# Low-rank projection, two-dimensional spectral filter and residual add over 16 batches

A Trainium2 kernel in raw Bass, and a series of changes to it. Each change is traced through the code, then its result is given.

The kernel takes 16 batches of 16 eight-row tiles through 20 slots of `xs`, which SP loads and stores. Per batch, TensorE projects 256 channels to 16 modes, transposes the tiles and runs a two-stage transform through `half` and `spec`; VectorE and TensorE turn the summed magnitudes into angular energy, from which VectorE takes peaks and a gain. The filtered spectrum is transformed back, expanded to 256 channels and added to the tile still in `xs`, while `stream` interleaves this tail of the old batch with the projection of the new one. ScalarE empties PSUM and computes squares and roots, VectorE folds, copies and adds, and GpSimd forms the third bf16 part of each row pair. The eight PSUM banks serve the stages in turn, and only semaphore waits, most with targets counted per batch by `Batch.at`, order the engines.

## The inputs

The reference program's inputs, by name, type and shape:

~~~text
x: float32 [16, 256, 128, 128]
L0_conv_w_in: float32 [16, 256]
L0_conv_w_out: float32 [256, 16]
~~~

## The kernel

This version passes the check below.

~~~python
from contextlib import ExitStack
import itertools
import math
import numpy as np
import concourse.bass as bass
from concourse import mybir
ALU = mybir.AluOpType
ACT = mybir.ActivationFunctionType
AX_X = mybir.AxisListType.X
F32 = mybir.dt.float32
BF16 = mybir.dt.bfloat16
FP8 = mybir.dt.float8e4
U32 = mybir.dt.uint32
P = 128
B, C, H, W = 16, 256, 128, 128
M = 16
NK = C // P
ROWS = 8
TILES = H // ROWS
SLOTS = 20
SPARE = SLOTS - TILES
GROUPS = 4
MG = M // GROUPS
HW_ = W // 2 + 1
NBINS = 180
BAND = 32
BANDS = P // BAND
PARTS = 3
WARM_BEFORE = {13: 8, 14: 8, 15: 20}
AHEAD = 2
LEAD = 1
STORES_AHEAD = 2
PHASES = 5
SLOT_TURNS = PHASES * TILES // SLOTS
UNITS = 2 * TILES
UROWS = ROWS // 2
PAIRS = TILES // 2
PAIR_AT = {2 * pair - 2: pair for pair in range(2, PAIRS)}
TERMS = [(0, 0), (1, 0), (2, 0), (0, 1), (1, 1), (2, 1), (0, 2), (1, 2)]
TERMS_OF = [(0, 3), (3, 6), (6, 8)]
HIGH_RATIO, ALPHA, BETA = 0.3, 1.2, 0.8
NEAR2 = 15.0 ** 2
FAR2 = 165.0 ** 2
NOT_A_PEAK = 2.0 ** -8
def spectrum_tables():
    kh = np.arange(H)
    kw = np.arange(HW_)
    wrap = lambda k: (k + 64) % 128 - 64
    y = np.stack([wrap(kh)[:, None] + 0 * kw, wrap(-kh)[:, None] + 0 * kw])
    x = np.stack([wrap(kw) + 0 * kh[:, None], wrap(-kw) + 0 * kh[:, None]])
    f = np.float32
    theta64 = np.arctan2(y.astype(np.float64), x.astype(np.float64))
    theta = (np.degrees(theta64 + math.pi) - 0.5).astype(f)
    high = np.sqrt((y * y + x * x).astype(f)) > f(HIGH_RATIO * 64)
    degrees = np.round(np.degrees(theta64 + math.pi) % 180.0, 9) % 180.0
    bins = np.clip(np.ceil(degrees) - 1, 0, NBINS - 1).astype(np.int64)
    bins = (bins + NBINS // 2) % NBINS
    bins[0][~high[0]] = -1
    bins[1][~high[1] | (x[0] == 0) | (x[0] == -64)] = -1
    assert abs(ALPHA - 1 - (1 - BETA)) < 1e-12
    swing = np.where(high[0], ALPHA - 1, 0.0).astype(f)
    to_columns = lambda a: np.ascontiguousarray(a.transpose(1, 0, 2))
    return to_columns(theta), to_columns(bins.astype(f)), swing
def place_table():
    n = np.arange(P)
    weight_part = np.array([w for w, _ in TERMS])[n // M]
    return np.concatenate([n[:, None] % M == np.arange(M), n[:, None] // M == np.arange(ROWS),
                           np.stack([-(weight_part > 0).astype(int), -(weight_part > 1).astype(int)], axis=1)],
                          axis=1).astype(np.float32)
def column_tiers():
    bins = spectrum_tables()[1]
    tiers = []
    for first, end in itertools.pairwise((0, 20, 31, 42, 53, HW_)):
        reached = bins[:, :, first:end]
        reached = reached[reached >= 0]
        lo, hi = (0, NBINS) if first == 0 else (int(reached.min()), int(reached.max()) + 1)
        tiers.append((first, end, lo, hi))
    return tiers
def transform_tables():
    n = np.arange(P)
    turn = 2 * math.pi / P
    cos = np.cos(turn * (np.outer(n, n) % P))
    sin = np.sin(turn * (np.outer(n, n) % P))
    fold_cos = np.cos(turn * (n[:64, None] + 0.5) * n)
    fold_sin = np.sin(turn * (n[:64, None] + 0.5) * n)
    re_rows = np.concatenate([2 * cos[1:64], cos[0:1]]) / P
    im_rows = np.concatenate([cos[64:65], -2 * sin[1:64]]) / P
    tables = {
        "cos_sin_cos_w": np.concatenate([cos[:, :HW_], -sin[:, :HW_], cos[:, :HW_]], axis=1) / P,
        "fold_re": np.concatenate([fold_cos, fold_sin]),
        "fold_im": np.concatenate([fold_cos, -fold_sin]),
        "back_h": np.concatenate([fold_cos.T, fold_sin.T], axis=1),
        "back_w": np.concatenate([re_rows, im_rows]),
        "sine_back_w": np.concatenate([im_rows[1:], im_rows[0:1], -re_rows[63:], -re_rows[:63]]),
        "late_sine_back_w": -np.concatenate([im_rows[1:], im_rows[0:1], -re_rows[63:], -re_rows[:63]]),
        "ident": np.eye(P),
        "gather": np.zeros((P, P)) + ((n % BAND < PARTS) * (1.0 / M / 4))[:, None],
    }
    ends = np.cumsum([a.shape[1] for a in tables.values()])
    places = {name: slice(int(end) - a.shape[1], int(end)) for (name, a), end in zip(tables.items(), ends)}
    return np.concatenate(list(tables.values()), axis=1).astype(np.float32), places
def spectral_filter(nc, x, w_in_t, w_out_t, mats, theta, bins, bin_numbers, swing, places, out):
    tiers = column_tiers()
    onehot_len = sum((end - first) * (hi - lo) for first, end, lo, hi in tiers)
    x_tiles = x.rearrange("b (k p) (t r) w -> b t p k (r w)", k=NK, r=ROWS)
    out_tiles = out.rearrange("b (k p) (t r) w -> b t p k (r w)", k=NK, r=ROWS)
    with ExitStack() as ctx:
        def sb(name, shape, dt=F32):
            return ctx.enter_context(nc.sbuf_tensor(name, shape, dt))
        def sem(name):
            return ctx.enter_context(nc.semaphore(name))
        xs = sb("x_slots", [P, SLOTS, NK, ROWS * W])
        mats_sb = sb("mats_sb", [P, mats.shape[1]])
        w_in_sb = sb("w_in_sb", [P, NK, BAND])
        w_terms = sb("w_terms", [P, C], BF16)
        pick = sb("pick", [P, PARTS, ROWS, len(TERMS) * M], FP8)
        theta_sb = sb("theta_sb", [P, 2, HW_])
        onehot_sb = sb("onehot_sb", [P, onehot_len], FP8)
        first_bins = sb("first_column_bins", [P, NBINS], BF16)
        by_tier, at = [], 0
        free_slots = xs[:, TILES:SLOTS].rearrange("p s k n -> p (s k n)")
        neg_onehot = free_slots.bitcast(BF16)[:, 0:onehot_len]
        for first, end, lo, hi in tiers:
            n = (end - first) * (hi - lo)
            by_tier.append([a[:, at:at + n].rearrange("p (k b) -> p k b", k=end - first)
                            for a in (onehot_sb[:], neg_onehot)])
            at += n
        tables_at = (SPARE - 1) * NK * ROWS * W
        bins_sb = free_slots[:, tables_at:tables_at + 2 * HW_].rearrange("p (s k) -> p s k", s=2)
        numbers_sb = free_slots[:, tables_at + 256:tables_at + 256 + NBINS]
        places_sb = free_slots[:, tables_at + 448:tables_at + 448 + M + ROWS + 2]
        w_out_8 = free_slots[:, tables_at + 512:tables_at + 512 + C]
        w_left = free_slots[:, tables_at + 768:tables_at + 768 + C]
        w_part = free_slots[:, tables_at + 1024:tables_at + 1024 + C // 2].bitcast(BF16)
        swing_sb = sb("swing_sb", [P, HW_])
        image = sb("image", [P, 2 * M * HW_])
        xt = image[:, 32:32 + M * H].rearrange("p (m h) -> p m h", m=M)
        half_done = image[:].rearrange("p (m c k) -> p m c k", m=M, c=2)
        late_rows = sb("late_rows", [P, M, ROWS])
        spectrum = sb("spectrum", [P, M, 2 * HW_])
        pc = sb("projected", [P, 2 * W])
        GW = MG * HW_
        room = sb("room", [P, 7 * GW])
        stack = [room[:, 256 + 256 * s:512 + 256 * s].bitcast(BF16) for s in range(2)]
        y_parts = [room[:, 768 + 384 * s:1152 + 384 * s].bitcast(BF16).rearrange("p (i n) -> p i n", i=PARTS)
                   for s in range(2)]
        y_rest = room[:, 1536:1792]
        parts = sb("magnitude_parts", [P, PARTS * HW_ + BAND - PARTS], BF16)
        energy = sb("energy", [P, NBINS + 2])
        gain = sb("gain", [P, HW_])
        small = sb("small", [P, 4])
        top = sb("top", [P, 8])
        top_at = sb("top_at", [P, 8], U32)
        matrix = {name: mats_sb[:, columns] for name, columns in transform_tables()[1].items()}
        turned = spectrum[:].rearrange("p m k -> p (m k)")[:, 0:H * M]
        by_mode = turned.rearrange("p (h m) -> p m h", m=M)
        squares = [room[:, g * 2 * GW:(g + 1) * 2 * GW].rearrange("p (c n) -> p c n", c=2) for g in range(2)]
        roots = [room[:, (4 + g) * GW:(5 + g) * GW] for g in range(2)]
        rest = room[:, HW_:2 * HW_]
        e_all = room[:, 0:182]
        smooth_a = room[:, 184:364]
        es = room[:, 368:550]
        level = room[:, 552:732]
        mask = room[:, 736:916]
        vals = room[:, 920:1100]
        dist = room[:, 1104:1364].rearrange("p (n s k) -> p n s k", n=2, s=2)
        near = room[:, 1368:1498].rearrange("p (s k) -> p s k", s=2)
        inside = room[:, 1500:1500 + HW_]
        both = room[:, 1632:1697]
        scaled = room[:, 1700:1765]
        ps = ctx.enter_context(nc.psum_tensor("ps", [P, 8, 512], F32))
        expanded = [ps[:, 2 * u:2 * u + 2, :] for u in range(2)]
        terms = [ps[:, 4 + 3 * s, :] for s in range(2)]
        pj = ps[:, 5, 0:2 * W]
        tr = ps[:, 5, 2 * W:4 * W].rearrange("p (r n) -> p r n", r=2)
        yp = ps[:, 6, 0:2 * W]
        half = [ps[:, 2 * g:2 * g + 2, 0:GW] for g in range(GROUPS)]
        back_h = [ps[:, g, :].rearrange("p (m n) -> p m n", m=MG) for g in range(GROUPS)]
        spec = [ps[:, 2 * g:2 * g + 2, 0:GW].rearrange("p c (m k) -> p c m k", m=MG) for g in range(GROUPS)]
        mag_sum = ps[:, 0, 0:HW_]
        e_bands = ps[:, 2, 0:NBINS]
        e_bcast = ps[:, 4, 0:NBINS + 2]
        tables_in = sem("tables_in")
        cleared = sem("cleared")
        x_loaded = [sem(f"x_loaded{s}") for s in range(SLOTS)]
        slot_free = [sem(f"slot_free{s}") for s in range(SLOTS)]
        projected = sem("projected_ready")
        pc_copied = sem("projected_copied")
        transposed = sem("transposed")
        xt_written = sem("projected_t_written")
        y_ready = sem("y_ready")
        y_high = sem("y_high")
        y_rested = sem("y_rested")
        y_middle = sem("y_middle")
        y_split = sem("y_split")
        picked = sem("picked")
        stacked = sem("stacked")
        ex_ready = sem("expanded_ready")
        added = sem("added")
        folded = sem("folded")
        u_ready = sem("u_ready")
        u_copied = sem("u_copied")
        z_ready = sem("z_ready")
        z_copied = sem("z_copied")
        squared = sem("squared")
        squares_added = sem("squares_added")
        rooted = sem("rooted")
        modes_summed = sem("modes_summed")
        parts_ready = sem("parts_ready")
        energy_ready = sem("energy_ready")
        energy_copied = sem("energy_copied")
        bcast_ready = sem("bcast_ready")
        gained = sem("gained")
        v_ready = sem("v_ready")
        v_copied = sem("v_copied")
        vec = sem("vector_step")
        N_TABLES = 7 + len(TERMS)
        class Batch:
            def __init__(self, first, turn=None):
                self.first, self.turn = first, turn
            def at(self, per_batch, n):
                count = per_batch * self.first + n
                return count if self.turn is None else count + self.turn * (PHASES * per_batch)
            def number(self):
                return self.at(1, 0)
            def slot(self, t):
                return (TILES * self.first + t) % SLOTS
            def uses(self, t):
                n = (TILES * self.first + t) // SLOTS
                return n if self.turn is None else n + self.turn * SLOT_TURNS
            def freed(self, t):
                return (self.uses(t) + (1 if self.slot(t) >= TILES else 0)) * 16
            def before(self):
                return Batch(self.first - 1, self.turn)
        def batches(eng, step):
            step(Batch(0))
            with eng.Fori(0, (B - 1) // PHASES) as turn:
                for phase in range(1, 1 + PHASES):
                    step(Batch(phase, turn))
        block = ctx.enter_context(nc.Block())
        @block.sync
        def _(sp):
            sp.wait_ge(cleared, 1)
            sp.dma_start(w_in_sb[:, :, 0:M], w_in_t.rearrange("(k p) m -> p k m", k=NK)).then_inc(tables_in, 16)
            sp.dma_start(mats_sb[:], mats).then_inc(tables_in, 16)
            def load(b, t):
                slot = b.slot(t)
                if b.turn is not None:
                    sp.wait_ge(slot_free[slot], b.freed(t))
                sp.dma_start(xs[:, slot], x_tiles[b.number(), t]).then_inc(x_loaded[slot], 16)
            def store(b, t):
                sp.wait_ge(added, b.at(UNITS, 2 * t + 2))
                slot = b.slot(t)
                sp.dma_start(out_tiles[b.number(), t], xs[:, slot]).then_inc(slot_free[slot], 16)
            def step(b):
                for t in range(TILES):
                    if b.first > 0 and t >= SPARE:
                        for stored in range(STORES_AHEAD if t == SPARE else 1):
                            store(b.before(), t - SPARE + stored + (0 if t == SPARE else STORES_AHEAD - 1))
                    load(b, t)
                    if b.turn is None and t == 0:
                        for term in range(len(TERMS)):
                            sp.dma_start(w_out_8[M * term:M * term + M, :], w_out_t).then_inc(tables_in, 16)
                        sp.dma_start(places_sb, places).then_inc(tables_in, 16)
                        sp.dma_start(theta_sb[:], theta).then_inc(tables_in, 16)
                        sp.dma_start(bins_sb, bins).then_inc(tables_in, 16)
                        sp.dma_start(numbers_sb, bin_numbers).then_inc(tables_in, 16)
                        sp.dma_start(swing_sb[:], swing).then_inc(tables_in, 16)
                if b.first > 0:
                    for t in range(TILES - SPARE - 1 + STORES_AHEAD, TILES):
                        store(b.before(), t)
            batches(sp, step)
            for t in range(TILES):
                store(Batch(B - 1), t)
            for slot in range(SLOTS):
                total = len(range(slot, B * TILES, SLOTS))
                sp.wait_ge(slot_free[slot], 16 * (total + (1 if slot >= TILES else 0)))
        @block.tensor
        def _(pe):
            def project(b, t):
                pe.wait_ge(x_loaded[b.slot(t)], (b.uses(t) + 1) * 16)
                if t >= 1:
                    pe.wait_ge(xt_written, b.at(TILES, t))
                for k in range(NK):
                    for j in range(BANDS):
                        rows = j if t < TILES // 2 else BANDS - 1 - j
                        mm = nc.tensor.matmul(pj[BAND * j:BAND * j + BAND, :], w_in_sb[:, k, :],
                                              xs[:, b.slot(t), k, 2 * W * rows:2 * W * rows + 2 * W],
                                              start=(k == 0), stop=(k == NK - 1),
                                              tile_position=(0, BAND * j), skip_group_check=True)
                mm.then_inc(projected, 1)
            def turn_tile(b, t):
                pe.wait_ge(pc_copied, b.at(TILES, t + 1))
                for r in range(2):
                    to = r if t < TILES // 2 else 1 - r
                    mm = nc.tensor.transpose(tr[:, to, :], pc[:, W * r:W * r + W], matrix["ident"])
                mm.then_inc(transposed, 1)
            def keep_warm(products, bank=6):
                for _ in range(products):
                    nc.tensor.matmul(ps[:, bank, 0:C], w_terms[:, 0:P], w_terms[:], start=True, stop=True,
                                     skip_group_check=True)
            def filter_rows(b, pair):
                if pair == 0:
                    pe.wait_ge(v_copied, b.at(GROUPS, GROUPS))
                else:
                    pe.wait_ge(y_rested, b.at(PAIRS, pair))
                for i in range(2):
                    t = 2 * pair + i
                    above = min(t, TILES - 1 - t)
                    for sine in range(2):
                        table = matrix["back_w" if not sine else "sine_back_w" if t < TILES // 2 else "late_sine_back_w"]
                        at = P * (TILES // 2 * sine + above)
                        mm = nc.tensor.matmul(yp[:, W * i:W * i + W], turned[:, at:at + P], table,
                                              start=(sine == 0), stop=(sine == 1), skip_group_check=True)
                mm.then_inc(y_ready, 1)
            def pick_terms(b, u):
                pair, i = divmod(u // 2, 2)
                for r in range(UROWS):
                    row = UROWS * (u % 2) + r
                    stands = row if u // 2 < TILES // 2 else ROWS - 1 - row
                    for part in range(PARTS):
                        mm = nc.tensor.matmul(terms[u % 2][:, W * r:W * r + W], pick[:, part, stands, :],
                                              y_parts[pair % 2][:, part, W * i:W * i + W],
                                              start=(part == 0), stop=(part == PARTS - 1), skip_group_check=True)
                mm.then_inc(picked, 1)
            def expand(b, u):
                pe.wait_ge(stacked, b.at(UNITS, u + 1))
                if u >= 2:
                    pe.wait_ge(added, b.at(UNITS, u - 1))
                if (u + 2) % 4 == 0 and u + 2 < UNITS:
                    pe.wait_ge(y_split, b.at(PAIRS, (u + 2) // 4 + 1))
                for k in range(NK):
                    mm = nc.tensor.matmul(expanded[u % 2][:, k, :], w_terms[:, P * k:P * k + P], stack[u % 2],
                                          start=True, stop=True, skip_group_check=True)
                mm.then_inc(ex_ready, 1)
            def stream(old, new):
                if old:
                    keep_warm(10, 7)
                    filter_rows(old, 0)
                    keep_warm(10, 7)
                    filter_rows(old, 1)
                    pe.wait_ge(y_split, old.at(PAIRS, 1))
                    keep_warm(1, 7)
                    pick_terms(old, 0)
                lead, ahead = (LEAD, AHEAD) if old else (0, 0)
                for s in range(max(TILES + lead, TILES + 1) if new else TILES + 1):
                    for u in (2 * s, 2 * s + 1):
                        if old and 1 <= u <= UNITS:
                            expand(old, u - 1)
                        if old and u + 1 < UNITS:
                            pick_terms(old, u + 1)
                        if u % 2 == 0 and old and s in PAIR_AT:
                            filter_rows(old, PAIR_AT[s])
                        if new and ahead <= s - lead < TILES:
                            if u % 2 == 0 and s - lead in WARM_BEFORE:
                                keep_warm(WARM_BEFORE[s - lead])
                            (turn_tile if u % 2 else project)(new, s - lead)
                if new:
                    keep_warm(6)
            def transform(b):
                pe.wait_ge(folded, b.at(TILES // 2, TILES // 2))
                if b.first > 0:
                    pe.wait_ge(added, b.at(UNITS, 0))
                for g in range(GROUPS):
                    for m in range(MG):
                        place = slice(2 * HW_ * (m % 2), 2 * HW_ * (m % 2) + 2 * HW_)
                        for d in range(2):
                            table = matrix["cos_sin_cos_w"][:, HW_ * d:HW_ * d + 2 * HW_]
                            mm = nc.tensor.matmul(half[g][64 * d:64 * d + 64, m // 2, place],
                                                  xt[:, MG * g + m, 64 * d:64 * d + 64], table,
                                                  start=True, stop=True, tile_position=(0, 64 * d),
                                                  skip_group_check=True)
                    mm.then_inc(u_ready, 1)
                for g in range(GROUPS):
                    pe.wait_ge(u_copied, b.at(GROUPS, g + 1))
                    for c, table in enumerate(("fold_re", "fold_im")):
                        mm = nc.tensor.matmul(spec[g][:, c], matrix[table], half_done[:, MG * g:MG * g + MG, c, :],
                                              start=True, stop=True, skip_group_check=True)
                    mm.then_inc(z_ready, 1)
            def sum_modes(b):
                pe.wait_ge(z_copied, b.at(2 * GROUPS, 2))
                for g in range(GROUPS):
                    pe.wait_ge(rooted, b.at(GROUPS, g + 1))
                    for m in range(MG):
                        mm = nc.tensor.matmul(mag_sum, matrix["ident"], roots[g % 2][:, HW_ * m:HW_ * m + HW_],
                                              start=(g == 0 and m == 0), stop=(g == GROUPS - 1 and m == MG - 1),
                                              skip_group_check=True)
                    mm.then_inc(modes_summed, 1)
            def sum_bins(b):
                if b.turn is None:
                    pe.wait_ge(slot_free[SLOTS - 1], 16)
                pe.wait_ge(parts_ready, b.at(1, 1))
                columns = [(first + i, lo, hi, table[:, i]) for (first, end, lo, hi), (table, _) in
                           zip(tiers, by_tier) for i in range(end - first)]
                for k, lo, hi, counts in columns:
                    j = k % BANDS
                    mm = nc.tensor.matmul(e_bands[BAND * j:BAND * j + BAND, lo:hi],
                                          parts[:, PARTS * k:PARTS * k + BAND],
                                          counts if k else first_bins[:],
                                          start=(k < BANDS), stop=(k >= HW_ - BANDS),
                                          tile_position=(0, BAND * j), skip_group_check=True)
                mm.then_inc(energy_ready, 1)
                pe.wait_ge(energy_copied, b.at(2, 2))
                nc.tensor.matmul(e_bcast, matrix["gather"], energy[:], start=True, stop=True).then_inc(bcast_ready, 1)
            def back(b):
                for g in range(GROUPS):
                    pe.wait_ge(gained, b.at(GROUPS, g + 1))
                    for m in range(MG):
                        mm = nc.tensor.matmul(back_h[g][:, m, :], spectrum[:, MG * g + m, 1:1 + P], matrix["back_h"],
                                              start=True, stop=True, skip_group_check=True)
                    mm.then_inc(v_ready, 1)
            def step(b):
                if b.first > 0:
                    for t in range(AHEAD):
                        project(b, t)
                        keep_warm(4)
                        turn_tile(b, t)
                        keep_warm(6)
                    keep_warm(12)
                    back(b.before())
                stream(b.before() if b.first > 0 else None, b)
                transform(b)
                sum_modes(b)
                keep_warm(8, 1)
                sum_bins(b)
            pe.wait_ge(cleared, 1)
            pe.wait_ge(tables_in, 16 * N_TABLES)
            batches(pe, step)
            back(Batch(B - 1))
            stream(Batch(B - 1), None)
        @block.scalar
        def _(act):
            def copy_projected(b, t):
                act.wait_ge(projected, b.at(TILES, t + 1))
                nc.scalar.copy(pc[:], pj).then_inc(pc_copied, 1)
            def write_turned(b, t):
                act.wait_ge(transposed, b.at(TILES, t + 1))
                if t > TILES // 2:
                    act.wait_ge(folded, b.at(TILES // 2, t - TILES // 2))
                to = xt[:, :, ROWS * t:ROWS * t + ROWS] if t < TILES // 2 else late_rows[:]
                rows = to.rearrange("p m (j r) -> p r j m", r=2)
                src = tr.rearrange("p r (j m) -> p r j m", j=BANDS)[:, :, :, 0:M]
                nc.scalar.copy(rows, src).then_inc(xt_written, 1)
            def high_part(b, pair):
                act.wait_ge(y_ready, b.at(PAIRS, pair + 1))
                if pair >= 2:
                    act.wait_ge(picked, b.at(UNITS, 4 * (pair - 1)))
                nc.scalar.copy(y_parts[pair % 2][:, 0, :], yp).then_inc(y_high, 1)
            def copy_terms(b, u):
                act.wait_ge(picked, b.at(UNITS, u + 1))
                if u >= 2:
                    act.wait_ge(ex_ready, b.at(UNITS, u - 1))
                nc.scalar.copy(stack[u % 2], terms[u % 2]).then_inc(stacked, 1)
            def stream(old, new):
                if old:
                    high_part(old, 0)
                    high_part(old, 1)
                    copy_terms(old, 0)
                lead, ahead = (LEAD, AHEAD) if old else (0, 0)
                for s in range(max(TILES + lead, TILES + 1) if new else TILES + 1):
                    for u in (2 * s, 2 * s + 1):
                        if old and u + 1 < UNITS:
                            copy_terms(old, u + 1)
                        if u % 2 == 0 and old and s in PAIR_AT:
                            high_part(old, PAIR_AT[s])
                        if new and ahead <= s - lead < TILES:
                            (write_turned if u % 2 else copy_projected)(new, s - lead)
            def transform(b):
                for g in range(GROUPS):
                    act.wait_ge(u_ready, b.at(GROUPS, g + 1))
                    to = half_done[:, MG * g:MG * g + MG].rearrange("p (i m) c k -> p i (m c k)", i=2)
                    nc.scalar.copy(to, half[g]).then_inc(u_copied, 1)
                def square(g):
                    act.wait_ge(z_ready, b.at(GROUPS, g + 1))
                    for c in (1, 0):
                        if g >= 2 and c == 0:
                            act.wait_ge(rooted, b.at(GROUPS, g - 1))
                        nc.scalar.activation(squares[g % 2][:, c].rearrange("p (m k) -> p m k", m=MG),
                                             spec[g][:, c], ACT.Square).then_inc(squared, 1)
                def root(g):
                    act.wait_ge(squares_added, b.at(GROUPS, g + 1))
                    if g >= 2:
                        act.wait_ge(modes_summed, b.at(GROUPS, g - 1))
                    nc.scalar.activation(roots[g % 2], squares[g % 2][:, 0], ACT.Sqrt).then_inc(rooted, 1)
                square(0)
                square(1)
                for g in range(2, GROUPS):
                    root(g - 2)
                    square(g)
                root(GROUPS - 2)
                root(GROUPS - 1)
            def copy_energy(b):
                act.wait_ge(energy_ready, b.at(1, 1))
                n = NBINS // 2
                nc.scalar.copy(energy[:, 1:1 + n], e_bands[:, n:NBINS]).then_inc(energy_copied, 1)
                nc.scalar.copy(energy[:, 1 + n:1 + NBINS], e_bands[:, 0:n]).then_inc(energy_copied, 1)
            def back(b):
                act.wait_ge(v_ready, b.at(GROUPS, GROUPS))
                for g in range(2):
                    nc.scalar.copy(by_mode[:, MG * g:MG * g + MG, :], back_h[g]).then_inc(v_copied, 1)
            def step(b):
                if b.first > 0:
                    for t in range(AHEAD):
                        copy_projected(b, t)
                        write_turned(b, t)
                    back(b.before())
                stream(b.before() if b.first > 0 else None, b)
                transform(b)
                copy_energy(b)
            nc.scalar.preload_act_table(ACT.Sqrt)
            batches(act, step)
            back(Batch(B - 1))
            stream(Batch(B - 1), None)
        @block.gpsimd
        def _(pool):
            def split(b, pair):
                pool.wait_ge(y_middle, b.at(PAIRS, pair + 1))
                part = y_parts[pair % 2]
                nc.gpsimd.tensor_tensor(part[:, 2, :], y_rest, part[:, 1, :], ALU.subtract).then_inc(y_split, 1)
            def step(b):
                for pair in range(PAIRS):
                    split(b.before(), pair)
            with pool.Fori(0, (B - 1) // PHASES) as turn:
                for phase in range(1, 1 + PHASES):
                    step(Batch(phase, turn))
            for pair in range(PAIRS):
                split(Batch(B - 1), pair)
        @block.vector
        def _(dve):
            nc.vector.memset(w_in_sb[:], 0.0).then_inc(cleared, 1)
            nc.vector.memset(parts[:], 0.0).then_inc(vec, 1)
            nc.vector.memset(energy[:], 0.0).then_inc(vec, 1)
            nc.vector.memset(pick[:], 0.0).then_inc(vec, 1)
            dve.wait_ge(vec, 3)
            dve.wait_ge(tables_in, 16 * N_TABLES)
            for (first, end, lo, hi), (k_bins, neg_bins) in zip(tiers, by_tier):
                shape = [P, end - first, hi - lo]
                numbers = numbers_sb[:, None, lo:hi].to_broadcast(shape)
                for s, to in enumerate((k_bins, neg_bins)):
                    nc.vector.tensor_tensor(to, numbers, bins_sb[:, s, first:end, None].to_broadcast(shape),
                                            ALU.is_equal, saturate=False).then_inc(vec, 1)
            same_mode, in_row = places_sb[:, 0:M], places_sb[:, M:M + ROWS]
            for part, (first, end) in enumerate(TERMS_OF):
                shape = [P, ROWS, M]
                for term in range(first, end):
                    nc.vector.tensor_tensor(pick[:, part, :, M * term:M * term + M],
                                            same_mode[:, None, :].to_broadcast(shape),
                                            in_row[:, :, None].to_broadcast(shape), ALU.mult,
                                            saturate=False).then_inc(vec, 1)
            first_only = 3 + 2 * len(tiers) + len(TERMS)
            nc.vector.tensor_copy(w_part, w_out_8).then_inc(vec, 1)
            dve.wait_ge(vec, first_only + 1)
            for n, less in enumerate((places_sb[:, M + ROWS:M + ROWS + 1], places_sb[:, M + ROWS + 1:M + ROWS + 2])):
                left = w_left if n == 0 else w_out_8
                nc.vector.scalar_tensor_tensor(out=left, in0=w_part, scalar=less, in1=w_out_8 if n == 0 else w_left,
                                               op0=ALU.mult, op1=ALU.add).then_inc(vec, 1)
                dve.wait_ge(vec, first_only + 2 + 2 * n)
                nc.vector.tensor_copy(w_part if n == 0 else w_terms[:], left).then_inc(vec, 1)
                dve.wait_ge(vec, first_only + 3 + 2 * n)
            nc.vector.tensor_tensor(onehot_sb[:], onehot_sb[:], neg_onehot,
                                    ALU.add, saturate=False).then_inc(vec, 1)
            SETUP = first_only + 6
            dve.wait_ge(vec, SETUP)
            quarter = NBINS // SPARE
            for i in range(SPARE):
                some = slice(quarter * i, quarter * i + quarter)
                nc.vector.tensor_copy(first_bins[:, some], onehot_sb[:, some]).then_inc(slot_free[TILES + i], 16)
            STEPS = 26
            def stream(old, new):
                def fold(t):
                    dve.wait_ge(xt_written, new.at(TILES, t + 1))
                    h = ROWS * (TILES - 1 - t)
                    upper = xt[:, :, h:h + ROWS]
                    nc.vector.tensor_tensor(xt[:, :, 64 + h:64 + h + ROWS], upper, late_rows[:], ALU.subtract)
                    nc.vector.tensor_tensor(upper, upper, late_rows[:], ALU.add).then_inc(folded, 1)
                def add(u):
                    dve.wait_ge(ex_ready, old.at(UNITS, u + 1))
                    rows = xs[:, old.slot(u // 2), :, UROWS * W * (u % 2):UROWS * W * (u % 2 + 1)]
                    nc.vector.tensor_tensor(rows, expanded[u % 2], rows, ALU.add).then_inc(added, 1)
                def take_high(pair):
                    dve.wait_ge(y_high, old.at(PAIRS, pair + 1))
                    if pair >= 1:
                        dve.wait_ge(y_split, old.at(PAIRS, pair))
                    nc.vector.tensor_tensor(y_rest, yp, y_parts[pair % 2][:, 0, :], ALU.subtract).then_inc(y_rested, 1)
                    dve.wait_ge(y_rested, old.at(PAIRS, pair + 1))
                    nc.vector.tensor_copy(y_parts[pair % 2][:, 1, :], y_rest).then_inc(y_middle, 1)
                if old:
                    take_high(0)
                    take_high(1)
                lead, ahead = (LEAD, AHEAD) if old else (0, 0)
                for s in range(max(TILES + lead, TILES + 1) if new else TILES + 1):
                    if old and 1 <= s <= TILES:
                        add(2 * s - 1)
                    if old and s in PAIR_AT:
                        take_high(PAIR_AT[s])
                    if old and s < TILES:
                        add(2 * s)
                    if new and TILES // 2 <= s - lead < TILES:
                        fold(s - lead)
            def transform(b):
                def add_squares(g):
                    dve.wait_ge(squared, b.at(2 * GROUPS, 2 * g + 2))
                    nc.vector.tensor_tensor(squares[g % 2][:, 0], squares[g % 2][:, 0], squares[g % 2][:, 1],
                                            ALU.add).then_inc(squares_added, 1)
                def copy_spectrum(g):
                    for c in range(2):
                        nc.vector.tensor_copy(spectrum[:, MG * g:MG * g + MG, HW_ * c:HW_ * c + HW_],
                                              spec[g][:, c]).then_inc(z_copied, 1)
                for g in range(GROUPS):
                    add_squares(g)
                    copy_spectrum(g)
            def direct(b):
                taken = [0]
                def note(ins):
                    taken[0] += 1
                    ins.then_inc(vec, 1)
                def settle():
                    dve.wait_ge(vec, b.at(STEPS, SETUP + taken[0]))
                def link(ins):
                    note(ins)
                    settle()
                dve.wait_ge(modes_summed, b.at(GROUPS, GROUPS))
                part = parts[:, 0:PARTS * HW_].rearrange("p (k i) -> p i k", i=PARTS)
                link(nc.vector.tensor_copy(part[:, 0], mag_sum))
                link(nc.vector.tensor_tensor(rest, mag_sum, part[:, 0], ALU.subtract))
                link(nc.vector.tensor_copy(part[:, 1], rest))
                nc.vector.tensor_tensor(part[:, 2], rest, part[:, 1], ALU.subtract).then_inc(parts_ready, 1)
                dve.wait_ge(bcast_ready, b.at(1, 1))
                link(nc.vector.tensor_copy(e_all, e_bcast))
                link(nc.vector.scalar_tensor_tensor(out=smooth_a, in0=e_all[:, 1:181], scalar=2.0,
                                                    in1=e_all[:, 0:180], op0=ALU.mult, op1=ALU.add))
                nc.vector.memset(small[:, 3:4], 0.0)
                link(nc.vector.tensor_tensor_reduce(out=es[:, 1:181], in0=smooth_a, in1=e_all[:, 2:182], scale=1.0,
                                                    scalar=0.0, op0=ALU.add, op1=ALU.add, accum_out=small[:, 0:1]))
                note(nc.vector.tensor_copy(es[:, 0:1], es[:, 180:181]))
                note(nc.vector.tensor_copy(es[:, 181:182], es[:, 1:2]))
                link(nc.vector.tensor_scalar(small[:, 1:2], small[:, 0:1], 1.0 / NBINS, None, ALU.mult))
                link(nc.vector.scalar_tensor_tensor(out=level, in0=es[:, 0:180], scalar=small[:, 1:2],
                                                    in1=es[:, 2:182], op0=ALU.max, op1=ALU.max))
                link(nc.vector.tensor_tensor(mask, es[:, 1:181], level, ALU.is_gt))
                link(nc.vector.scalar_tensor_tensor(out=vals, in0=mask, scalar=NOT_A_PEAK, in1=es[:, 1:181],
                                                    op0=ALU.max, op1=ALU.mult))
                nc.vector.memset(small[:, 3:4], 0.0)
                link(nc.vector.max(top[:], vals))
                note(nc.vector.tensor_scalar(small[:, 2:3], top[:, 1:2], small[:, 1:2], -1e30, ALU.is_le, ALU.mult))
                link(nc.vector.max_index(top_at[:], top[:], vals))
                note(nc.vector.tensor_scalar(dist[:, 0], theta_sb[:], top_at[:, 0:1], None, ALU.subtract))
                link(nc.vector.tensor_scalar(dist[:, 1], theta_sb[:], top_at[:, 1:2], None, ALU.subtract))
                link(nc.vector.tensor_tensor(dist, dist, dist, ALU.mult))
                link(nc.vector.scalar_tensor_tensor(out=dist, in0=dist, scalar=NEAR2 + FAR2, in1=dist,
                                                    op0=ALU.subtract, op1=ALU.mult))
                link(nc.vector.scalar_tensor_tensor(out=near, in0=dist[:, 1], scalar=small[:, 2:3], in1=dist[:, 0],
                                                    op0=ALU.add, op1=ALU.max))
                link(nc.vector.tensor_scalar(inside, near[:, 1], -NEAR2 * FAR2, None, ALU.is_ge))
                link(nc.vector.scalar_tensor_tensor(out=both, in0=near[:, 0], scalar=-NEAR2 * FAR2, in1=inside,
                                                    op0=ALU.is_ge, op1=ALU.add))
                link(nc.vector.scalar_tensor_tensor(out=scaled, in0=both, scalar=1.0, in1=swing_sb[:],
                                                    op0=ALU.subtract, op1=ALU.mult))
                link(nc.vector.tensor_scalar(gain[:], scaled, 1.0, None, ALU.add))
                ends = spectrum[:].rearrange("p m (c k) -> p m c k", c=2)[:, :, :, 0:HW_:HW_ - 1]
                note(nc.vector.tensor_tensor(ends, ends,
                                             gain[:, None, None, 0:HW_:HW_ - 1].to_broadcast([P, M, 2, 2]), ALU.mult))
                ends_scaled = taken[0]
                re_0, re_64, im_0, im_64 = (spectrum[:, :, k] for k in (0, HW_ - 1, HW_, 2 * HW_ - 1))
                for g in range(GROUPS):
                    modes = slice(MG * g, MG * g + MG)
                    between = spectrum[:, modes, :].rearrange("p m (c k) -> p m c k", c=2)[:, :, :, 1:HW_ - 1]
                    ins = nc.vector.tensor_tensor(between, between,
                                                  gain[:, None, None, 1:HW_ - 1].to_broadcast([P, MG, 2, HW_ - 2]),
                                                  ALU.mult)
                    if g > 0:
                        ins.then_inc(gained, 1)
                    else:
                        dve.wait_ge(vec, b.at(STEPS, SETUP + ends_scaled))
                        link(nc.vector.tensor_tensor(im_0, im_0, re_64, ALU.add))
                        nc.vector.tensor_tensor(re_64, re_0, im_64, ALU.subtract).then_inc(gained, 1)
                assert taken[0] == STEPS, taken[0]
                dve.wait_ge(v_ready, b.at(GROUPS, GROUPS))
                for g in range(2, GROUPS):
                    nc.vector.tensor_copy(by_mode[:, MG * g:MG * g + MG, :], back_h[g]).then_inc(v_copied, 1)
            def step(b):
                stream(b.before() if b.first > 0 else None, b)
                transform(b)
                direct(b)
            batches(dve, step)
            stream(Batch(B - 1), None)
_INS = ["x", "w_in_t", "w_out_t", "mats", "theta", "bins", "bin_numbers", "swing", "places"]
def kernel(x, L0_conv_w_in, L0_conv_w_out):
    import concourse.bacc as bacc
    from concourse.bass_utils import run_bass_kernel_spmd
    theta, bins, swing = spectrum_tables()
    bin_numbers = np.tile(np.arange(NBINS, dtype=np.float32), (P, 1))
    arrays = dict(zip(_INS, [
        np.ascontiguousarray(x), np.ascontiguousarray(np.asarray(L0_conv_w_in).T),
        np.ascontiguousarray(np.asarray(L0_conv_w_out).T), transform_tables()[0], theta, bins, bin_numbers,
        swing, place_table(),
    ]))
    nc = bacc.Bacc("TRN2", target_bir_lowering=False, num_devices=1)
    args = [nc.dram_tensor(f"in_{n}", a.shape, mybir.dt.from_np(a.dtype), kind="ExternalInput").ap()
            for n, a in arrays.items()]
    out = nc.dram_tensor("out_0", (B, C, H, W), F32, kind="ExternalOutput").ap()
    spectral_filter(nc, *args, out)
    r = run_bass_kernel_spmd(nc, [{f"in_{n}": a for n, a in arrays.items()}], core_ids=[0])
    return r.results[0]["out_0"]
~~~

## The check

Each version is built for the chip and then run in the instruction-level simulator with its race detector on. The run must end, and the outputs must be finite and agree with the reference within bounds. A version can fail by a data race (a PSUM bank conflict among them), a semaphore race, a deadlock, NaN or inf, wrong values, a read of memory that it has not written, or a refusal by the build. The simulator fills memory that was never written with NaN and refuses most reads of bytes that still belong to an earlier tile.

## Change 1, to the kernel above

This one passes the check and is taken as given; a later change starts from it.

~~~diff
--- before.py
+++ after.py
@@ -176,10 +176,10 @@
         yp = ps[:, 6, 0:2 * W]
         half = [ps[:, 2 * g:2 * g + 2, 0:GW] for g in range(GROUPS)]
         back_h = [ps[:, g, :].rearrange("p (m n) -> p m n", m=MG) for g in range(GROUPS)]
-        spec = [ps[:, 2 * g:2 * g + 2, 0:GW].rearrange("p c (m k) -> p c m k", m=MG) for g in range(GROUPS)]
-        mag_sum = ps[:, 0, 0:HW_]
-        e_bands = ps[:, 2, 0:NBINS]
-        e_bcast = ps[:, 4, 0:NBINS + 2]
+        spec = [ps[:, 2 * s:2 * s + 2, 0:GW].rearrange("p c (m k) -> p c m k", m=MG) for s in range(2)]
+        mag_sum = ps[:, 4, 0:HW_]
+        e_bands = ps[:, 6, 0:NBINS]
+        e_bcast = ps[:, 7, 0:NBINS + 2]
         tables_in = sem("tables_in")
         cleared = sem("cleared")
         x_loaded = [sem(f"x_loaded{s}") for s in range(SLOTS)]
@@ -373,12 +373,14 @@
                     mm.then_inc(u_ready, 1)
                 for g in range(GROUPS):
                     pe.wait_ge(u_copied, b.at(GROUPS, g + 1))
+                    if g >= 2:
+                        pe.wait_ge(z_copied, b.at(2 * GROUPS, 2 * (g - 1)))
+                        pe.wait_ge(squared, b.at(2 * GROUPS, 2 * (g - 1)))
                     for c, table in enumerate(("fold_re", "fold_im")):
-                        mm = nc.tensor.matmul(spec[g][:, c], matrix[table], half_done[:, MG * g:MG * g + MG, c, :],
+                        mm = nc.tensor.matmul(spec[g % 2][:, c], matrix[table], half_done[:, MG * g:MG * g + MG, c, :],
                                               start=True, stop=True, skip_group_check=True)
                     mm.then_inc(z_ready, 1)
             def sum_modes(b):
-                pe.wait_ge(z_copied, b.at(2 * GROUPS, 2))
                 for g in range(GROUPS):
                     pe.wait_ge(rooted, b.at(GROUPS, g + 1))
                     for m in range(MG):
@@ -421,7 +423,7 @@
                 stream(b.before() if b.first > 0 else None, b)
                 transform(b)
                 sum_modes(b)
-                keep_warm(8, 1)
+                keep_warm(8)
                 sum_bins(b)
             pe.wait_ge(cleared, 1)
             pe.wait_ge(tables_in, 16 * N_TABLES)
@@ -472,11 +474,13 @@
                     nc.scalar.copy(to, half[g]).then_inc(u_copied, 1)
                 def square(g):
                     act.wait_ge(z_ready, b.at(GROUPS, g + 1))
-                    for c in (1, 0):
-                        if g >= 2 and c == 0:
-                            act.wait_ge(rooted, b.at(GROUPS, g - 1))
+                    for n, c in enumerate((1, 0)):
+                        if n == 1:
+                            act.wait_ge(z_copied, b.at(2 * GROUPS, 2 * g + 1))
+                            if g >= 2:
+                                act.wait_ge(rooted, b.at(GROUPS, g - 1))
                         nc.scalar.activation(squares[g % 2][:, c].rearrange("p (m k) -> p m k", m=MG),
-                                             spec[g][:, c], ACT.Square).then_inc(squared, 1)
+                                             spec[g % 2][:, c], ACT.Square).then_inc(squared, 1)
                 def root(g):
                     act.wait_ge(squares_added, b.at(GROUPS, g + 1))
                     if g >= 2:
@@ -598,17 +602,21 @@
                     if new and TILES // 2 <= s - lead < TILES:
                         fold(s - lead)
             def transform(b):
+                def copy_spectrum(g):
+                    dve.wait_ge(z_ready, b.at(GROUPS, g + 1))
+                    modes = slice(MG * g, MG * g + MG)
+                    for c in range(2):
+                        if c == 1:
+                            dve.wait_ge(squared, b.at(2 * GROUPS, 2 * g + 1))
+                        nc.vector.tensor_copy(spectrum[:, modes, HW_ * c:HW_ * c + HW_],
+                                              spec[g % 2][:, c]).then_inc(z_copied, 1)
                 def add_squares(g):
                     dve.wait_ge(squared, b.at(2 * GROUPS, 2 * g + 2))
                     nc.vector.tensor_tensor(squares[g % 2][:, 0], squares[g % 2][:, 0], squares[g % 2][:, 1],
                                             ALU.add).then_inc(squares_added, 1)
-                def copy_spectrum(g):
-                    for c in range(2):
-                        nc.vector.tensor_copy(spectrum[:, MG * g:MG * g + MG, HW_ * c:HW_ * c + HW_],
-                                              spec[g][:, c]).then_inc(z_copied, 1)
                 for g in range(GROUPS):
+                    copy_spectrum(g)
                     add_squares(g)
-                    copy_spectrum(g)
             def direct(b):
                 taken = [0]
                 def note(ins):
~~~

## Change 2, to the kernel above

~~~diff
--- before.py
+++ after.py
@@ -373,8 +373,11 @@
                     mm.then_inc(u_ready, 1)
                 for g in range(GROUPS):
                     pe.wait_ge(u_copied, b.at(GROUPS, g + 1))
+                    if g >= 2:
+                        pe.wait_ge(z_copied, b.at(2 * GROUPS, 2 * (g - 1)))
+                        pe.wait_ge(squared, b.at(2 * GROUPS, 2 * (g - 1)))
                     for c, table in enumerate(("fold_re", "fold_im")):
-                        mm = nc.tensor.matmul(spec[g][:, c], matrix[table], half_done[:, MG * g:MG * g + MG, c, :],
+                        mm = nc.tensor.matmul(spec[g % 2][:, c], matrix[table], half_done[:, MG * g:MG * g + MG, c, :],
                                               start=True, stop=True, skip_group_check=True)
                     mm.then_inc(z_ready, 1)
             def sum_modes(b):
~~~

The change makes the second-stage matmuls of TensorE's `transform` write `spec[g % 2]`, with waits on `z_copied` and `squared` from the third group on. Two things are to be checked: whether `square(g)` and `copy_spectrum(g)` read the banks that the matmuls filled for that group, and whether the added waits can be met by work that does not itself wait for those matmuls.

`spec` still has four entries, with `spec[g]` in banks 2g and 2g + 1. The matmuls now put group 2 in `spec[0]` and group 3 in `spec[1]`, banks 0 to 3. `square(g)` reads `spec[g][:, c]`, and so does `copy_spectrum(g)`: banks 4 and 5 for group 2, banks 6 and 7 for group 3. The last writer there is the first stage, through `half[2]` and `half[3]`, which fills the same 260 columns of each bank on 128 partitions. The readers therefore get written, finite numbers, but only the transform along the width, before `fold_re` and `fold_im` are applied.

Group 2 waits for 2 `z_copied` and 2 `squared`, all made by group 0 from `z_ready` 1. Group 3 waits for 4 of each, made by groups 0 and 1 from `z_ready` 2. None of that work needs `z_ready` 3, so the waits are met and the kernel ends.

Modes 8 to 15 of `spectrum`, half of the 16, are then wrong, and so are their magnitudes in `mag_sum`. Both feed the filtered rows added to `x`, so the output is wrong.

Verdict: it gives wrong values.

Result: the version gave wrong values.

~~~text
output 0 (16, 256, 128, 128): relative error 5.285e-01 (under 2e-2 is asked for); farthest at (10, 222, 6, 11): 0.841981828212738 for 6.678672790527344
~~~

## Change 3, on top of change 1

This one passes the check and is taken as given; a later change starts from it.

~~~diff
--- before.py
+++ after.py
@@ -26,16 +26,14 @@
 BAND = 32
 BANDS = P // BAND
 PARTS = 3
-WARM_BEFORE = {13: 8, 14: 8, 15: 20}
-AHEAD = 2
-LEAD = 1
+AHEAD = 3
+LEAD = 0
 STORES_AHEAD = 2
 PHASES = 5
 SLOT_TURNS = PHASES * TILES // SLOTS
 UNITS = 2 * TILES
 UROWS = ROWS // 2
 PAIRS = TILES // 2
-PAIR_AT = {2 * pair - 2: pair for pair in range(2, PAIRS)}
 TERMS = [(0, 0), (1, 0), (2, 0), (0, 1), (1, 1), (2, 1), (0, 2), (1, 2)]
 TERMS_OF = [(0, 3), (3, 6), (6, 8)]
 HIGH_RATIO, ALPHA, BETA = 0.3, 1.2, 0.8
@@ -295,16 +293,14 @@
                     to = r if t < TILES // 2 else 1 - r
                     mm = nc.tensor.transpose(tr[:, to, :], pc[:, W * r:W * r + W], matrix["ident"])
                 mm.then_inc(transposed, 1)
-            def keep_warm(products, bank=6):
-                for _ in range(products):
-                    nc.tensor.matmul(ps[:, bank, 0:C], w_terms[:, 0:P], w_terms[:], start=True, stop=True,
-                                     skip_group_check=True)
             def filter_rows(b, pair):
                 if pair == 0:
                     pe.wait_ge(v_copied, b.at(GROUPS, GROUPS))
                 else:
                     pe.wait_ge(y_rested, b.at(PAIRS, pair))
                 for i in range(2):
+                    if pair == 1 and i == 1:
+                        pe.wait_ge(y_split, b.at(PAIRS, 1))
                     t = 2 * pair + i
                     above = min(t, TILES - 1 - t)
                     for sine in range(2):
@@ -335,12 +331,8 @@
                 mm.then_inc(ex_ready, 1)
             def stream(old, new):
                 if old:
-                    keep_warm(10, 7)
                     filter_rows(old, 0)
-                    keep_warm(10, 7)
                     filter_rows(old, 1)
-                    pe.wait_ge(y_split, old.at(PAIRS, 1))
-                    keep_warm(1, 7)
                     pick_terms(old, 0)
                 lead, ahead = (LEAD, AHEAD) if old else (0, 0)
                 for s in range(max(TILES + lead, TILES + 1) if new else TILES + 1):
@@ -349,14 +341,10 @@
                             expand(old, u - 1)
                         if old and u + 1 < UNITS:
                             pick_terms(old, u + 1)
-                        if u % 2 == 0 and old and s in PAIR_AT:
-                            filter_rows(old, PAIR_AT[s])
+                        if u % 2 == 0 and old and s % 2 == 1 and (s + 1) // 2 + 1 < PAIRS:
+                            filter_rows(old, (s + 1) // 2 + 1)
                         if new and ahead <= s - lead < TILES:
-                            if u % 2 == 0 and s - lead in WARM_BEFORE:
-                                keep_warm(WARM_BEFORE[s - lead])
                             (turn_tile if u % 2 else project)(new, s - lead)
-                if new:
-                    keep_warm(6)
             def transform(b):
                 pe.wait_ge(folded, b.at(TILES // 2, TILES // 2))
                 if b.first > 0:
@@ -415,15 +403,11 @@
                 if b.first > 0:
                     for t in range(AHEAD):
                         project(b, t)
-                        keep_warm(4)
                         turn_tile(b, t)
-                        keep_warm(6)
-                    keep_warm(12)
                     back(b.before())
                 stream(b.before() if b.first > 0 else None, b)
                 transform(b)
                 sum_modes(b)
-                keep_warm(8)
                 sum_bins(b)
             pe.wait_ge(cleared, 1)
             pe.wait_ge(tables_in, 16 * N_TABLES)
@@ -463,8 +447,8 @@
                     for u in (2 * s, 2 * s + 1):
                         if old and u + 1 < UNITS:
                             copy_terms(old, u + 1)
-                        if u % 2 == 0 and old and s in PAIR_AT:
-                            high_part(old, PAIR_AT[s])
+                        if u % 2 == 0 and old and s % 2 == 1 and (s + 1) // 2 + 1 < PAIRS:
+                            high_part(old, (s + 1) // 2 + 1)
                         if new and ahead <= s - lead < TILES:
                             (write_turned if u % 2 else copy_projected)(new, s - lead)
             def transform(b):
@@ -595,8 +579,8 @@
                 for s in range(max(TILES + lead, TILES + 1) if new else TILES + 1):
                     if old and 1 <= s <= TILES:
                         add(2 * s - 1)
-                    if old and s in PAIR_AT:
-                        take_high(PAIR_AT[s])
+                    if old and s % 2 == 1 and (s + 1) // 2 + 1 < PAIRS:
+                        take_high((s + 1) // 2 + 1)
                     if old and s < TILES:
                         add(2 * s)
                     if new and TILES // 2 <= s - lead < TILES:
~~~

## Change 4, on top of change 3

~~~diff
--- before.py
+++ after.py
@@ -293,14 +293,16 @@
                     to = r if t < TILES // 2 else 1 - r
                     mm = nc.tensor.transpose(tr[:, to, :], pc[:, W * r:W * r + W], matrix["ident"])
                 mm.then_inc(transposed, 1)
+            def keep_warm(products, bank=6):
+                for _ in range(products):
+                    nc.tensor.matmul(ps[:, bank, 0:C], w_terms[:, 0:P], w_terms[:], start=True, stop=True,
+                                     skip_group_check=True)
             def filter_rows(b, pair):
                 if pair == 0:
                     pe.wait_ge(v_copied, b.at(GROUPS, GROUPS))
                 else:
                     pe.wait_ge(y_rested, b.at(PAIRS, pair))
                 for i in range(2):
-                    if pair == 1 and i == 1:
-                        pe.wait_ge(y_split, b.at(PAIRS, 1))
                     t = 2 * pair + i
                     above = min(t, TILES - 1 - t)
                     for sine in range(2):
~~~

The change adds back the definition of `keep_warm` and removes the `y_split` wait that `filter_rows` made for pair 1. Two things are to be checked: whether `filter_rows(old, 1)` writes `yp` only after pair 0's readers of it have finished, and whether `pick_terms(old, 0)` is ordered after the writes of all three parts of `y_parts[0]`.

`filter_rows(old, 1)` still begins with the wait for `y_rested` at 1 of the old batch. VectorE makes that increment with the subtraction in `take_high(0)`, which reads `yp` after waiting for `y_high` at 1, ScalarE's copy of `yp`. Both readers of pair 0 are complete, so the write of `yp` is ordered.

`pick_terms(old, 0)` comes next on TensorE and has no wait of its own. For its first row it reads `y_parts[0]` part 0, then part 1, then part 2. Part 0 was written by `high_part(0)`, covered by `y_high` 1 and so by `y_rested` 1. Part 1 is written by `tensor_copy` into `y_parts[pair % 2][:, 1, :]`, which VectorE issues after it has waited for `y_rested` 1 itself and which signals `y_middle`. TensorE has waited for nothing past the subtraction, so its part 1 matmul can read the buffer during that copy.

Part 2, written by GpSimd and signalled by `y_split` 1, is unordered in the same way, but the loop over `part` meets part 1 first. The read of part 1 is a race.

Verdict: it fails with a data race.

Result: the version failed with a data race.

~~~text
RaceCondition: Single-core race (core 0)
READ(room) without proper synchronization with prior op WRITE(room) which is DVE instruction #99, but this READ is only synchronized with DVE instructions through #98.
Prior Instruction I-9620 : DVE TensorCopy wait:S[y_rested]>=R[DVE_tmp_9615] out=[dt.bfloat16@room_set+1792:[[3640, 128], [1, 256]]] in=[dt.float32@room_set+1536:[[1820, 128], [1, 256]]]  update:S[y_middle]++1
Current Instruction I-1490 :  PE Matmult out=[dt.float32@ps_set+2048:[[4096, 128], [1, 128]]] in=[dt.bfloat16@room_set+1792:[[3640, 128], [1, 128]], dt.float8e4@pick_set+1024:[[3072, 128], [1, 128]]] start_tensor_calc=False stop_tensor_calc=False tile_size=(128, 128) tile_position=(0, 0) 
~~~

## Change 5, to the kernel above

~~~diff
--- before.py
+++ after.py
@@ -378,7 +378,6 @@
                                               start=True, stop=True, skip_group_check=True)
                     mm.then_inc(z_ready, 1)
             def sum_modes(b):
-                pe.wait_ge(z_copied, b.at(2 * GROUPS, 2))
                 for g in range(GROUPS):
                     pe.wait_ge(rooted, b.at(GROUPS, g + 1))
                     for m in range(MG):
@@ -413,10 +412,7 @@
                 if b.first > 0:
                     for t in range(AHEAD):
                         project(b, t)
-                        keep_warm(4)
                         turn_tile(b, t)
-                        keep_warm(6)
-                    keep_warm(12)
                     back(b.before())
                 stream(b.before() if b.first > 0 else None, b)
                 transform(b)
~~~

The change removes the `z_copied` wait at the head of `sum_modes` and the warming products around the early `project` and `turn_tile` calls. Two things are to be checked: whether the first write of `mag_sum` comes after `copy_spectrum(0)` has finished reading bank 0, and whether `project`, `turn_tile` and `back` are ordered by their own waits alone.

`mag_sum` is `ps[:, 0, 0:HW_]`, and `spec[0]` is banks 0 and 1. VectorE runs `add_squares(0)` and then `copy_spectrum(0)`, whose first `tensor_copy` reads bank 0 and makes the batch's first `z_copied`. TensorE's first matmul in `sum_modes` now waits only for `rooted` at 1. `root(0)` makes that after `squares_added` at 1, which is `add_squares(0)`, one VectorE instruction before the copy. The second stage's own waits are on `u_copied`, made by ScalarE.

Nothing orders the copy against the write of `mag_sum`. Both cover 128 partitions of bank 0, and the Trainium skill's PSUM page gives no arbitration between two engines there. This is a race in the first batch.

`project` waits for `x_loaded` and, from tile 1, `xt_written`; `turn_tile` waits for `pc_copied`; `back` waits for `gained`. For tile 0, the readers of `spec[2]` in bank 5 precede `parts_ready`, which `sum_bins` waited for. The removed products held no wait, so this second place holds, and the fault is the unguarded bank 0.

Verdict: it fails with a data race.

Result: the version failed with a data race.

~~~text
PsumBankConflict: PSUM bank conflict (core 0): PE WRITE(ps) and the earlier DVE READ(ps) both use PSUM bank 0, partitions 0-31, and nothing orders them: the earlier instruction is DVE instruction #50 and engine PE is only synchronized with DVE instructions through #49. Two engines may not access one 2048-byte PSUM bank within the same 32-partition quadrant at the same time, reads included and whether or not their bytes overlap (here partitions 0-127 on DVE and 0-127 on PE): the bank is one single-ported RAM per partition and the hardware does not arbitrate. On trn2 the NEFF runs to completion and NRT reports TRAINIUM_NC_ERROR_TYPE_PSUM_COLLISION (NRT_EXEC_COMPLETED_WITH_ERR, code 1004), a colliding read can return corrupted data and a colliding Activation or DVE write is mostly dropped; measured for every pairing of a PE write, an Activation read or write and a DVE read or write in one block, clean across quadrants and across banks. Order the two with a semaphore wait, or put them on different banks. (neuron-cc's scheduler fences such pairs, in a pass concourse does not run; Tile serializes the accesses to each PSUM bank.)
[cut]
~~~
